# A change to a kernel

A Trainium2 kernel in Tile for eight cores. Each change is traced through the code before it is run; then its result is given, and at the end why.

## The inputs

From the reference program:

~~~python
kernel_name = 'mk_hybrid_d1_jaxref_r8_71bbf6'
~~~

The reference program's inputs, by name, type and shape, before any split over the cores:

~~~text
L0_attn_a_in_features: bfloat16 [8, 512, 128]
L0_attn_a_w_q: bfloat16 [1024, 128]
L0_attn_a_w_k: bfloat16 [1024, 128]
L0_attn_a_w_v: bfloat16 [1024, 128]
L0_attn_a_w_o: bfloat16 [128, 1024]
L0_attn_b_Wq: bfloat16 [16, 128, 64]
L0_attn_b_Wk: bfloat16 [16, 128, 64]
L0_attn_b_Wv: bfloat16 [16, 128, 64]
L0_attn_b_Wo: bfloat16 [1024, 128]
L0_attn_b_gamma: bfloat16 [128]
L0_attn_b_beta: bfloat16 [128]
L0_ffn_Win: bfloat16 [128, 64]
L0_ffn_bin_: bfloat16 [64]
L0_ffn_W1: bfloat16 [64, 16]
L0_ffn_b1: bfloat16 [64, 16]
L0_ffn_W2: bfloat16 [64, 16]
L0_ffn_b2: bfloat16 [64]
L0_ffn_Wout: bfloat16 [64, 128]
L0_ffn_bout: bfloat16 [128]
~~~

## The kernel

This version passes the check below.

~~~python
import heapq
from concourse import bass, mybir
F32 = mybir.dt.float32
BF16 = mybir.dt.bfloat16
ACT = mybir.ActivationFunctionType
ALU = mybir.AluOpType
ENG = mybir.EngineType
AX = mybir.AxisListType.X
def input_shard_spec():
    cores = ("core_a", "core_b", "hbm")
    return {
        "L0_attn_a_in_features": (cores, None, None),
        "L0_attn_b_Wq": (cores, None, None),
        "L0_attn_b_Wk": (cores, None, None),
    }
PE_COL = 0.55
LAT = {"PE": 190, "DVE": 130, "ACT": 150, "POOL": 170, "DMA": 0}
def c_pe(cols, n=1):
    return {"PE": max(cols * PE_COL, 27.0 * n)}
def dve_ps(n):
    return 66 + n / 0.96
def act_ps(n):
    return 51 + 0.833 * n
class Op:
    __slots__ = ("cost", "fn", "reads", "writes", "take", "give", "bias", "deps", "succ", "prio", "eng", "end", "idx", "start", "after", "name", "ready0")
    def __init__(self, name, cost, fn, reads, writes, take, give, bias, ready0):
        self.name, self.cost, self.fn, self.reads, self.writes = name, cost, fn, reads, writes
        self.take, self.give, self.bias, self.ready0 = take, give, bias, ready0
        self.deps, self.succ, self.after = set(), [], set()
class Plan:
    def __init__(self):
        self.ops = []
    def op(self, name, cost, fn, r=(), w=(), take=None, give=None, bias=0.0, ready=0.0):
        o = Op(name, cost, fn, tuple(r), tuple(w), take, give, bias, ready)
        self.ops.append(o)
        return o
    def schedule(self, slots, caps):
        last_w, readers = {}, {}
        for i, o in enumerate(self.ops):
            o.idx = i
            for k in o.reads:
                if k in last_w:
                    o.deps.add(last_w[k])
                readers.setdefault(k, []).append(o)
            for k in o.writes:
                if k in last_w:
                    o.deps.add(last_w[k])
                for q in readers.pop(k, ()):
                    if q is not o:
                        o.deps.add(q)
                last_w[k] = o
            o.deps.discard(o)
            for d in o.deps:
                d.succ.append(o)
        for o in reversed(self.ops):
            c = min(o.cost.values())
            o.prio = c + max([s.prio + 160 for s in o.succ], default=0.0)
        free = {kind: [(0.0, s) for s in ids] for kind, ids in slots.items()}
        last_give = {}
        held, place = {}, {}
        count = {}
        tfree = {"PE": 0.0, "DVE": 0.0, "ACT": 0.0, "POOL": 0.0, "DMA": 0.0}
        pend = {o.idx: len(o.deps) for o in self.ops}
        avail = [o for o in self.ops if not o.deps]
        order = []
        left = len(self.ops)
        while left:
            best = None
            for o in avail:
                base = o.ready0
                slot = None
                if o.take:
                    tag, kind = o.take
                    cap = caps.get(tag.split(".")[0])
                    if not free[kind] or (cap and count.get(tag.split(".")[0], 0) >= cap):
                        continue
                    slot = min(free[kind])
                    base = max(base, slot[0])
                for e, c in o.cost.items():
                    t = base
                    for d in o.deps:
                        lat = 0 if (d.eng == e and e in ("PE", "POOL")) else LAT[d.eng]
                        if d.end + lat > t:
                            t = d.end + lat
                    t = max(t, tfree[e])
                    key = (t, -(o.prio - o.bias), t + c)
                    if best is None or key < best[0]:
                        best = (key, o, e, c, slot, t)
            assert best is not None, ("stuck", [o.name for o in avail][:20], held)
            _, o, e, c, slot, t = best
            o.start, o.end, o.eng = t, t + c, e
            tfree[e] = t + c
            if o.take:
                tag, kind = o.take
                free[kind].remove(slot)
                held[tag] = (kind, slot[1])
                place[tag] = slot[1]
                if slot[1] in last_give:
                    o.after.add(last_give[slot[1]])
                g = tag.split(".")[0]
                count[g] = count.get(g, 0) + 1
            if o.give:
                kind, s = held.pop(o.give)
                free[kind].append((o.end + 60, s))
                last_give[s] = o
                count[o.give.split(".")[0]] -= 1
            order.append((t, o, e))
            avail.remove(o)
            left -= 1
            for s in o.succ:
                pend[s.idx] -= 1
                if not pend[s.idx]:
                    avail.append(s)
        return order, place, max(o.end for o in self.ops)
    def emission(self, order):
        queues = {e: [] for e in ("DMA", "ACT", "DVE", "POOL", "PE")}
        n = 0
        for _, o, e in order:
            queues[e].append(o)
            n += 1
        done, pos, out = set(), {e: 0 for e in queues}, []
        while len(out) < n:
            for e, q in queues.items():
                if pos[e] < len(q) and all(d.idx in done for d in q[pos[e]].deps | q[pos[e]].after):
                    o = q[pos[e]]
                    pos[e] += 1
                    done.add(o.idx)
                    out.append(o)
                    break
            else:
                raise AssertionError("no order")
        return out
class Slots:
    def __init__(self):
        self.tiles, self.place = {}, {}
    def __call__(self, tag):
        return self.tiles[self.place[tag]]
def kernel(tc, ins, outs):
    nc = tc.nc
    x_in = ins["L0_attn_a_in_features"]
    out = outs[0]
    plan, ps = Plan(), Slots()
    op = plan.op
    V, A, G, T = nc.vector, nc.scalar, nc.gpsimd, nc.tensor
    with (
        tc.sbuf_pool(name="const", bufs=1) as cp,
        tc.psum_pool(name="ps", bufs=1) as pp,
    ):
        def sb(name, shape, dt=BF16):
            return cp.tile(shape, dt, name=name)
        for i in range(2):
            ps.tiles["S%d" % i] = pp.tile([128, 1024], F32, name="psS%d" % i)
        for i in range(4):
            ps.tiles["M%d" % i] = pp.tile([128, 512], F32, name="psM%d" % i)
        ff = lambda n: ins["L0_ffn_" + n]
        x0 = sb("x0", [128, 4, 128])
        wqa, wka, wva = (sb(n, [128, 8, 128]) for n in ("wqa", "wka", "wva"))
        woa = sb("woa", [128, 1024])
        wqb, wkb = sb("wqb", [128, 2, 64]), sb("wkb", [128, 2, 64])
        win1, w1bc = sb("win1", [128, 64]), sb("w1bc", [128, 1024])
        wout = sb("wout", [128, 128])
        w2, b1row, win0 = sb("w2", [128, 8]), sb("b1row", [1, 1024]), sb("win0", [128, 64])
        binrow, b2, bout = sb("binrow", [1, 64]), sb("b2", [128, 1]), sb("bout", [1, 128])
        wvb, wob = sb("wvb", [128, 16, 64]), sb("wob", [128, 8, 128])
        gam, bet = sb("gam", [128, 128]), sb("bet", [128, 128])
        sy, sc = nc.sync.dma_start, nc.scalar.dma_start
        sy(out=x0[:], in_=x_in[0].rearrange("(t p) d -> p t d", p=128))
        sc(out=wqa[:], in_=ins["L0_attn_a_w_q"][:, :].rearrange("(p c) i -> p c i", p=128))
        sy(out=wka[:], in_=ins["L0_attn_a_w_k"][:, :].rearrange("(p c) i -> p c i", p=128))
        sc(out=woa[:], in_=ins["L0_attn_a_w_o"][:, :])
        sy(out=wva[:], in_=ins["L0_attn_a_w_v"][:, :].rearrange("(p c) i -> p c i", p=128))
        sy(out=wqb[:], in_=ins["L0_attn_b_Wq"][:, :, :].rearrange("h d e -> d h e"))
        sy(out=wkb[:], in_=ins["L0_attn_b_Wk"][:, :, :].rearrange("h d e -> d h e"))
        sy(out=w1bc[:], in_=ff("W1")[:, :].rearrange("m h -> (m h)").partition_broadcast(128))
        sy(out=win1[:], in_=ff("Win")[:, :])
        sy(out=win0[:], in_=ff("Win")[0, :].partition_broadcast(128))
        sy(out=binrow[:], in_=ff("bin_")[:].unsqueeze(0))
        sy(out=b1row[:], in_=ff("b1")[:, :].rearrange("m h -> (m h)").unsqueeze(0))
        sy(out=w2[:], in_=ff("W2")[:, :].rearrange("m (k c) -> (m k) c", k=2))
        for k in range(2):
            sy(out=wout[k::2, :], in_=ff("Wout")[:, :])
        for k in range(2):
            sy(out=b2[k::2, :], in_=ff("b2")[:].unsqueeze(1))
        sy(out=bout[:], in_=ff("bout")[:].unsqueeze(0))
        sy(out=wvb[:], in_=ins["L0_attn_b_Wv"][:, :, :].rearrange("h d e -> d h e"))
        sy(out=wob[:], in_=ins["L0_attn_b_Wo"][:, :].rearrange("(c p) d -> p c d", p=128))
        sy(out=bet[:], in_=ins["L0_attn_b_beta"][:].partition_broadcast(128))
        sy(out=gam[:], in_=ins["L0_attn_b_gamma"][:].partition_broadcast(128))
        nc.scalar.preload_act_table_set("natural_log_exp_and_others")
        ident = sb("ident", [128, 128])
        dummy = sb("dummy", [128, 512])
        epst = sb("epst", [128, 2], F32)
        vb = sb("vb", [128, 4, 132])
        va = sb("va", [128, 4, 16, 65])
        one1 = sb("one1", [1, 128])
        V.memset(dummy[:], 0.0)
        V.memset(ident[:], 1.0)
        G.affine_select(ident[:], ident[:], pattern=[[1, 128]], compare_op=ALU.is_equal, fill=0.0, base=0, channel_multiplier=-1)
        V.memset(epst[:, 0:1], 1e-5)
        V.memset(epst[:, 1:2], 1e-3)
        V.memset(vb[:, :, 128:129], 1.0)
        V.memset(va[:, :, :, 64:65], 1.0)
        V.memset(one1[:], 1.0)
        xnT1, tq = sb("xnT1", [128, 512]), sb("tq", [128, 512])
        x1, x2, x3 = (sb(n, [128, 4, 128], F32) for n in ("x1", "x2", "x3"))
        x4 = sb("x4", [128, 4, 128])
        lsum = sb("lsum", [128, 68], F32)
        xn3 = sb("xn3", [128, 4, 128])
        xnT2, xnT3, xnT4 = (sb(n, [128, 512]) for n in ("xnT2", "xnT3", "xnT4"))
        x2b = sb("x2b", [128, 4, 128], F32)
        ah = sb("ah", [128, 16, 128])
        amat, bmat = sb("amat", [128, 128]), sb("bmat", [128, 128])
        woT = sb("woT", [128, 8, 128])
        w2o, winc = sb("w2o", [128, 8, 128]), sb("winc", [128, 8, 64, 2])
        cb = sb("cb", [128, 128], F32)
        wind = sb("wind", [128, 64])
        w2s, g0 = sb("w2s", [128, 8], F32), sb("g0", [128, 128])
        def cols(t):
            return slice(t * 128, t * 128 + 128)
        def bf(tag, n):
            return ps(tag)[:, 0 : (n + 1) // 2].bitcast(BF16)
        def evac(name, tag, dst, src, n, r, w, bias=0.0, give=True, eng=("DVE", "ACT"), half=False):
            cost = {}
            if "DVE" in eng:
                cost["DVE"] = dve_ps(n / 2 if half else n)
            if "ACT" in eng:
                cost["ACT"] = act_ps(n)
            op(name, cost, lambda e: (V.tensor_copy if e == "DVE" else A.copy)(dst(), src()), r, w, give=tag if give else None, bias=bias)
        def ln(name, x, xk, ts, which=0, bias=0.0, bf_src=False, xn=None, xnT=None, one=False):
            n = len(ts)
            st, mv = sb("st_" + name, [128, n, 6], F32), sb("mv_" + name, [128, n, 2], F32)
            lg, rs = sb("lg_" + name, [128, n], F32), sb("rs_" + name, [128, n], F32)
            k = lambda s: s + "_" + name
            for j, t in enumerate(ts):
                op(k("stats"), {"DVE": 202}, lambda e, j=j, t=t: V.bn_stats(st[:, j, :], x[:, t, :]), [xk(t)], [k("st%d" % j)], bias=bias, ready=2450 if bf_src else 0)
                op(k("aggr"), {"DVE": 75}, lambda e, j=j: V.bn_aggr(mv[:, j, :], st[:, j, :]), [k("st%d" % j)], [k("mv%d" % j)], bias=bias)
            op(k("ln"), {"ACT": 188}, lambda e: A.activation(lg[:], mv[:, :, 1], ACT.Ln, bias=epst[:, which : which + 1]), [k("mv%d" % j) for j in range(n)], [k("lg")], bias=bias)
            op(k("rs"), {"ACT": 95}, lambda e: A.activation(rs[:], lg[:], ACT.Exp, scale=-0.5), [k("lg")], [k("rs")], bias=bias)
            if xnT is None:
                return mv, rs
            if xn is None:
                xn = sb("xn_" + name, [128, 4, 128])
            f0 = 0
            if one:
                f0 = 1
                for t in ts:
                    G.memset(xn[:, t, 0:1], 1.0)
            tag = "mm." + k("pt")
            for j, t in enumerate(ts):
                op(k("xn"), {"DVE": 225 if bf_src else 257}, lambda e, j=j, t=t: V.tensor_scalar(xn[:, t, f0:], x[:, t, f0:], mv[:, j, 0:1], rs[:, j : j + 1], ALU.subtract, ALU.mult),
                   [xk(t), k("mv%d" % j), k("rs")], [k("xn%d" % t)], bias=bias)
            for j, t in enumerate(ts):
                op(k("tr"), c_pe(128), lambda e, j=j, t=t: T.transpose(bf(tag, n * 128)[:, cols(j)], xn[:, t, :], ident[:]), [k("xn%d" % t)] + [k("pt0")] * (j > 0), [k("pt%d" % j)], take=(tag, "M") if j == 0 else None, bias=bias)
            evac(k("xnT"), tag, lambda: xnT[:, ts[0] * 128 : (ts[-1] + 1) * 128], lambda: bf(tag, n * 128), n * 128, [k("pt%d" % j) for j in range(n)], [k("xnT%d" % t) for t in ts], bias=bias, half=True)
        def fold_a():
            def f(e):
                for c in range(8):
                    T.matmul(ps("mm.pa")[:, :128], lhsT=wqa[:, c, :], rhs=wka[:, c, :], start=c == 0, stop=c == 7)
            op("pa", c_pe(1024), f, [], ["pa"], take=("mm.pa", "M"), ready=4300)
            evac("amat", "mm.pa", lambda: amat[:], lambda: ps("mm.pa")[:, :128], 128, ["pa"], ["amat"])
        def fold_v():
            wov = woa[:].rearrange("o (p c) -> o p c", c=8)
            def f(e):
                for c in range(8):
                    T.transpose(bf("mm.pw", 1024)[:, cols(c)], wov[:, :, c], ident[:])
            op("pw", c_pe(1024), f, [], ["pw"], take=("mm.pw", "M"), ready=5200)
            evac("woT", "mm.pw", lambda: woT[:].rearrange("p c j -> p (c j)"), lambda: bf("mm.pw", 1024), 1024, ["pw"], ["woT"], half=True)
            def f2(e):
                for c in range(8):
                    T.matmul(ps("mm.pb")[:, :128], lhsT=wva[:, c, :], rhs=woT[:, c, :], start=c == 0, stop=c == 7)
            op("pb", c_pe(1024), f2, ["woT"], ["pb"], take=("mm.pb", "M"), ready=6000)
            evac("bmat", "mm.pb", lambda: bmat[:], lambda: ps("mm.pb")[:, :128], 128, ["pb"], ["bmat"])
        def fold_b(bias):
            ahm = sb("ahm", [128, 2, 128])
            for src, nme in ((wqb, "wqT"), (wkb, "wkT")):
                dst = sb(nme, [128, 128])
                tag = "mm." + nme
                op("tr_" + nme, c_pe(128), lambda e, tag=tag, src=src: T.transpose(bf(tag, 128), src[:].rearrange("p h e -> p (h e)"), ident[:]), [], ["p" + nme], take=(tag, "M"), bias=bias, ready=7600)
                evac(nme, tag, lambda dst=dst: dst[:], lambda tag=tag: bf(tag, 128), 128, ["p" + nme], [nme], bias=bias, half=True)
                if nme == "wqT":
                    wqT = dst
                else:
                    wkT = dst
            for h in range(2):
                r = slice(64 * h, 64 * h + 64)
                tag = "mm.pah%d" % h
                op("pah", c_pe(128), lambda e, r=r, tag=tag: T.matmul(ps(tag)[:, :128], lhsT=wqT[r, :], rhs=wkT[r, :], start=True, stop=True), ["wqT", "wkT"], ["pah%d" % h], take=(tag, "M"), bias=bias)
                evac("ahm", tag, lambda h=h: ahm[:, h, :], lambda tag=tag: ps(tag)[:, :128], 128, ["pah%d" % h], ["ahm%d" % h], bias=bias)
            def f(e):
                with tc.collective(replica_groups=[list(range(8))], shared_outs=[ah[:]], sems=1) as cc:
                    (recv,) = cc.sems
                    cc.remote_dma_broadcast_einops(ah[:].rearrange("p (r h) j -> p r (h j)", r=8), ahm[:].rearrange("p h j -> p (h j)"), remote_sem=recv, repeat="R p f -> S p R f")
                    cc.wait_inc(recv, 16, acquire=[ah[:]])
            op("send_ah", {"POOL": 500}, f, ["ahm0", "ahm1"], ["ahs"], bias=bias)
            op("recv_ah", {"DMA": 2300}, lambda e: None, ["ahs"], ["ah"], bias=bias)
        def ffn_weights(bias):
            rd = 9000
            op("wind", {"DVE": 100}, lambda e: V.tensor_tensor(wind[:], win1[:], win0[:], ALU.subtract), [], ["wind"], bias=bias, ready=rd)
            op("wind0", {"DVE": 80}, lambda e: V.tensor_copy(wind[0:1, :], binrow[:]), ["wind"], ["wind"], bias=bias, ready=rd + 500)
            op("winc", {"POOL": 2330}, lambda e: G.tensor_tensor(winc[:], wind[:].unsqueeze(1).unsqueeze(3).to_broadcast([128, 8, 64, 2]), w1bc[:].rearrange("p (m k c) -> p c m k", k=2, c=8), ALU.mult), ["wind"], ["winc"], bias=bias)
            op("winc0", {"DVE": 1140}, lambda e: V.tensor_tensor(winc[0:1], winc[0:1], b1row[:].rearrange("p (m k c) -> p c m k", k=2, c=8), ALU.add), ["winc"], ["winc"], bias=bias)
            op("w2s", {"DVE": 70}, lambda e: V.tensor_copy(w2s[:], w2[:]), [], ["w2s"], bias=bias, ready=rd + 1500)
            op("w2o", {"POOL": 1850}, lambda e: G.tensor_tensor(w2o[:], wout[:].unsqueeze(1).to_broadcast([128, 8, 128]), w2s[:].unsqueeze(2).to_broadcast([128, 8, 128]), ALU.mult), ["w2s"], ["w2o"], bias=bias, ready=rd + 2500)
            op("g0", {"DVE": 135}, lambda e: V.tensor_scalar(g0[:], b2[:].to_broadcast([128, 128]), 0.5, None, ALU.mult), [], ["g0"], bias=bias, ready=rd + 5000)
            def f(e):
                T.matmul(ps("mm.pcb")[:, :128], lhsT=g0[:], rhs=wout[:], start=True, stop=False)
                T.matmul(ps("mm.pcb")[:, :128], lhsT=one1[:], rhs=bout[:], start=False, stop=True)
            op("pcb", c_pe(256), f, ["g0"], ["pcb"], take=("mm.pcb", "M"), bias=bias)
            evac("cb", "mm.pcb", lambda: cb[:], lambda: ps("mm.pcb")[:, :128], 128, ["pcb"], ["cb"], bias=bias)
        def ffn(name, x, xk, xnT, xnk, t, dst, dk, bias=0.0):
            k = lambda s: s + "_" + name
            xc, h = sb("xc_" + name, [128, 128], F32), sb("h_" + name, [128, 8, 128])
            op(k("xc"), {"POOL": 409}, lambda e: G.tensor_tensor(xc[:], x[:, t, :], cb[:], ALU.add), [xk, "cb"], [k("xc")], bias=bias + 600)
            tu = "S." + k("u")
            u = lambda: ps(tu)[:].rearrange("p (c q) -> p c q", q=128)
            def fu(e, cs):
                for c in cs:
                    T.matmul(u()[:, c, :], lhsT=winc[:, c].rearrange("p m k -> p (m k)"), rhs=xnT[:, cols(t)], start=True, stop=True)
            def f2(e):
                for c in range(8):
                    T.matmul(ps("mm." + k("pf"))[:, :128], lhsT=h[:, c, :], rhs=w2o[:, c, :], start=c == 0, stop=c == 7)
            hv = lambda c0, c1: h[:, c0:c1, :].rearrange("p c q -> p (c q)")
            op(k("u0"), c_pe(512), lambda e: fu(e, range(4)), [xnk, "winc"], [k("u0")], take=(tu, "S"), bias=bias)
            op(k("u1"), c_pe(512), lambda e: fu(e, range(4, 8)), [xnk, "winc", k("u0")], [k("u1")], bias=bias)
            op(k("h0"), {"DVE": 602}, lambda e: V.tensor_scalar(hv(0, 4), ps(tu)[:, 0:512], 0.0, None, ALU.max), [k("u0")], [k("h0")], bias=bias)
            op(k("h1"), {"ACT": 478}, lambda e: A.activation(hv(4, 8), ps(tu)[:, 512:1024], ACT.Relu), [k("u1"), k("h0")], [k("h1")], give=tu, bias=bias)
            op(k("pf"), c_pe(1024), f2, [k("h0"), k("h1"), "w2o"], [k("pf")], take=("mm." + k("pf"), "M"), bias=bias)
            op(k("dst"), {"DVE": 200}, lambda e: V.tensor_tensor(dst[:, t, :], ps("mm." + k("pf"))[:, :128], xc[:], ALU.add), [k("pf"), k("xc")], [dk], give="mm." + k("pf"), bias=bias)
        def proj_a(ts):
            n = len(ts)
            cs = slice(ts[0] * 128, (ts[-1] + 1) * 128)
            xk = ["xnT%d_l1_%d" % (t, ts[0]) for t in ts]
            q, v = "mm.ptq%d" % ts[0], "mm.pvb%d" % ts[0]
            op("ptq", c_pe(n * 128), lambda e: T.matmul(ps(q)[:, : n * 128], lhsT=amat[:], rhs=xnT1[:, cs], start=True, stop=True), xk + ["amat"], [q], take=(q, "M"))
            evac("tq", q, lambda: tq[:, cs], lambda: ps(q)[:, : n * 128], n * 128, [q], ["tq%d" % t for t in ts])
            def f(e):
                for j, t in enumerate(ts):
                    T.matmul(ps(v)[:, cols(j)], lhsT=xnT1[:, cols(t)], rhs=bmat[:], start=True, stop=True)
            op("pvb", c_pe(n * 128), f, xk + ["bmat"], [v], take=(v, "M"))
            evac("vb", v, lambda: vb[:, ts[0] : ts[0] + n, 0:128], lambda: ps(v)[:, : n * 128].rearrange("p (t j) -> p t j", j=128), n * 128, [v], ["vb%d" % t for t in ts])
        def attn_a(t, bias):
            w = (t + 1) * 128
            ts_, tp = "S.a%d" % t, "pv.a%d" % t
            pe = sb("pea_%d" % t, [128, 4, 128])
            l1 = ["xnT%d_l1_%d" % (kt, 2 * (kt // 2)) for kt in range(t + 1)]
            def f(e):
                for kt in range(t + 1):
                    T.matmul(ps(ts_)[:, cols(kt)], lhsT=xnT1[:, cols(kt)], rhs=tq[:, cols(t)], start=True, stop=True)
            def f2(e):
                for kt in range(t + 1):
                    T.matmul(ps(tp)[:, 0:129], lhsT=pe[:, kt, :], rhs=vb[:, kt, 0:129], start=kt == 0, stop=kt == t)
            k = lambda s: "%sa%d" % (s, t)
            op(k("s"), c_pe(w), f, l1 + ["tq%d" % t], [k("s")], take=(ts_, "S"), bias=bias)
            op(k("exp"), {"ACT": act_ps(w)}, lambda e: A.activation(pe[:, 0 : t + 1, :].rearrange("p a q -> p (a q)"), ps(ts_)[:, :w], ACT.Exp, scale=1.0 / 32.0), [k("s")], [k("pe")], give=ts_, bias=bias)
            op(k("mask"), {"POOL": 238}, lambda e: G.affine_select(pe[:, t, :], pe[:, t, :], pattern=[[1, 128]], compare_op=ALU.is_ge, fill=0.0, base=0, channel_multiplier=-1), [k("pe")], [k("pe")], bias=bias)
            op(k("pv"), c_pe((t + 1) * 129), f2, [k("pe")] + ["vb%d" % kt for kt in range(t + 1)], [k("pv")], take=(tp, "M"), bias=bias)
            op(k("rcp"), {"DVE": 71}, lambda e: V.reciprocal(lsum[:, 64 + t : 65 + t], ps(tp)[:, 128:129]), [k("pv")], [k("rcp")], bias=bias)
            op(k("x1"), {"DVE": 263}, lambda e: V.scalar_tensor_tensor(x1[:, t, :], ps(tp)[:, 0:128], lsum[:, 64 + t : 65 + t], x0[:, t, :], ALU.mult, ALU.add), [k("rcp")], ["x1_%d" % t], give=tp, bias=bias)
        thb = [sb("th%d" % t, [128, 16, 128]) for t in range(4)]
        def proj_b(t, bias):
            xk = "xnT%d_l3_%d" % (t, t)
            op("x2b%d" % t, {"POOL": 381}, lambda e: G.tensor_tensor(x2b[:, t, :], x2[:, t, :], bet[:], ALU.add), ["x2_%d" % t], ["x2b%d" % t], bias=bias + 6000)
            th = thb[t]
            for q4 in range(4):
                tag = "mm.th%d_%d" % (t, q4)
                def f(e, q4=q4, tag=tag):
                    for c in range(4):
                        T.matmul(ps(tag)[:, cols(c)], lhsT=ah[:, q4 * 4 + c, :], rhs=xnT3[:, cols(t)], start=True, stop=True)
                op("pth", c_pe(512), f, [xk, "ah"], [tag], take=(tag, "M"), bias=bias)
                evac("th", tag, lambda q4=q4: th[:, q4 * 4 : q4 * 4 + 4, :].rearrange("p h q -> p (h q)"), lambda tag=tag: ps(tag)[:], 512, [tag], ["th%d_%d" % (t, q4)], bias=bias)
            for hf in range(2):
                tag = "mm.va%d_%d" % (t, hf)
                op("pva", c_pe(512), lambda e, hf=hf, tag=tag: T.matmul(ps(tag)[:], lhsT=xnT3[:, cols(t)], rhs=wvb[:, hf * 8 : hf * 8 + 8, :].rearrange("p h e -> p (h e)"), start=True, stop=True), [xk], [tag], take=(tag, "M"), bias=bias)
                evac("va", tag, lambda hf=hf: va[:, t, hf * 8 : hf * 8 + 8, 0:64], lambda tag=tag: ps(tag)[:].rearrange("p (h e) -> p h e", e=64), 512, [tag], ["va%d_%d" % (t, hf)], bias=bias)
        PVG = [(0, 6), (6, 12), (12, 16)]
        def attn_b(t, bias):
            th = thb[t]
            blocks = [(q4, kt) for q4 in range(4) for kt in range(t, -1, -1)]
            pexp = sb("pexp%d" % t, [128, 4 * (t + 1), 512])
            loc = {}
            for b0 in range(0, len(blocks), 2):
                tag = "S.b%d_%d" % (t, b0)
                def f(e, b0=b0, tag=tag):
                    for u in range(2):
                        q4, kt = blocks[b0 + u]
                        T.matmul(ps(tag)[:, u * 512 : u * 512 + 512], lhsT=xnT3[:, cols(kt)], rhs=th[:, q4 * 4 : q4 * 4 + 4, :].rearrange("p h q -> p (h q)"), start=True, stop=True)
                bl = blocks[b0 : b0 + 2]
                op("s" + tag, c_pe(1024), f, ["th%d_%d" % (t, q4) for q4, _ in bl] + ["xnT%d_l3_%d" % (kt, kt) for _, kt in bl], [tag], take=(tag, "S"), bias=bias)
                op("e" + tag, {"ACT": 904}, lambda e, b0=b0, tag=tag: A.activation(pexp[:, b0 : b0 + 2, :].rearrange("p a q -> p (a q)"), ps(tag)[:], ACT.Exp, scale=0.125), [tag], ["p%d_%d_%d" % (t, q4, kt) for q4, kt in bl], give=tag, bias=bias)
                for u in range(2):
                    q4, kt = blocks[b0 + u]
                    loc[(q4, kt)] = b0 + u
                    if kt == t:
                        pk = "p%d_%d_%d" % (t, q4, kt)
                        def m(e, i=b0 + u):
                            dg = pexp[:, i, :].rearrange("p (h q) -> p h q", q=128)
                            G.affine_select(dg, dg, pattern=[[0, 4], [1, 128]], compare_op=ALU.is_ge, fill=0.0, base=0, channel_multiplier=-1)
                        op("m" + tag, {"POOL": 579}, m, [pk], [pk], bias=bias)
            ctx, ctxT = sb("ctx%d" % t, [128, 16, 64]), sb("ctxT%d" % t, [128, 8, 128])
            tpy = "py.%d" % t
            k = lambda s, i="": "%s%d_b%s" % (s, t, i)
            for gi, (h0, h1) in enumerate(PVG):
                n = h1 - h0
                tag = "pv.b%d_%d" % (t, gi)
                def f(e, h0=h0, h1=h1, tag=tag):
                    for h in range(h0, h1):
                        for kt in range(t + 1):
                            T.matmul(ps(tag)[:, (h - h0) * 65 : (h - h0) * 65 + 65], lhsT=pexp[:, loc[(h // 4, kt)], (h % 4) * 128 : (h % 4) * 128 + 128], rhs=va[:, kt, h, :], start=kt == 0, stop=kt == t)
                q4s = sorted({h // 4 for h in range(h0, h1)})
                hfs = sorted({h // 8 for h in range(h0, h1)})
                op("pv" + tag, c_pe(n * (t + 1) * 65, n * (t + 1)), f, ["p%d_%d_%d" % (t, q4, kt) for q4 in q4s for kt in range(t + 1)] + ["va%d_%d" % (kt, hf) for hf in hfs for kt in range(t + 1)], [k("pv", gi)], take=(tag, "M"), bias=bias)
                pv3 = lambda n=n, tag=tag: ps(tag)[:, 0 : n * 65].rearrange("p (h e) -> p h e", e=65)
                rl = lsum[:, t * 16 + h0 : t * 16 + h1]
                op("rc" + tag, {"DVE": 96}, lambda e, rl=rl, pv3=pv3: V.reciprocal(rl, pv3()[:, :, 64]), [k("pv", gi)], [k("rl", gi)], bias=bias)
                op("cx" + tag, {"DVE": dve_ps(n * 64)}, lambda e, rl=rl, pv3=pv3, h0=h0, h1=h1, n=n: V.tensor_tensor(ctx[:, h0:h1, :], pv3()[:, :, 0:64], rl.unsqueeze(2).to_broadcast([128, n, 64]), ALU.mult), [k("rl", gi)], [k("cx", gi)], give=tag, bias=bias)
                c0, c1 = h0 // 2, h1 // 2
                tt = "mm.ct%d_%d" % (t, gi)
                def f3(e, c0=c0, c1=c1, tt=tt):
                    for c in range(c0, c1):
                        T.transpose(bf(tt, 512)[:, cols(c - c0)], ctx[:, 2 * c : 2 * c + 2, :].rearrange("p h e -> p (h e)"), ident[:])
                op("tr" + tt, c_pe((c1 - c0) * 128), f3, [k("cx", gi)], [tt], take=(tt, "M"), bias=bias)
                evac("ctxT", tt, lambda c0=c0, c1=c1: ctxT[:, c0:c1, :].rearrange("p c q -> p (c q)"), lambda c0=c0, c1=c1, tt=tt: bf(tt, 512)[:, : (c1 - c0) * 128], (c1 - c0) * 128, [tt], [k("ctxT", gi)], bias=bias, half=True)
            def f4(e):
                for c in range(8):
                    T.matmul(ps("mm." + tpy)[:, :128], lhsT=ctxT[:, c, :], rhs=wob[:, c, :], start=c == 0, stop=c == 7)
            op("py%d" % t, c_pe(1024), f4, [k("ctxT", i) for i in range(3)], [tpy], take=("mm." + tpy, "M"), bias=bias)
            y = sb("y%d" % t, [128, 1, 128], F32)
            op("y%d" % t, {"DVE": 202}, lambda e: V.tensor_tensor(y[:, 0, :], ps("mm." + tpy)[:, :128], xn3[:, t, :], ALU.add), [tpy, "xn%d_l3_%d" % (t, t)], [k("y")], give="mm." + tpy, bias=bias)
            nm = "y%d" % t
            mv, rs = ln(nm, y, lambda _: k("y"), [0], which=1, bias=bias)
            yg = sb("yg%d" % t, [128, 128], F32)
            op("yg%d" % t, {"DVE": 263}, lambda e: V.scalar_tensor_tensor(yg[:], y[:, 0, :], mv[:, 0, 0:1], gam[:], ALU.subtract, ALU.mult), [k("y"), "mv0_" + nm], [k("yg")], bias=bias)
            op("x3%d" % t, {"DVE": 263}, lambda e: V.scalar_tensor_tensor(x3[:, t, :], yg[:], rs[:, 0:1], x2b[:, t, :], ALU.mult, ALU.add), [k("yg"), "rs_" + nm, "x2b%d" % t], ["x3_%d" % t], bias=bias)
        def gather(t0, n, bias=0.0):
            every = sb("every%d" % t0, [128, 8, n * 128])
            def f(e):
                mine = x4[:, t0 : t0 + n, :].rearrange("p t f -> p (t f)")
                with tc.collective(replica_groups=[list(range(8))], shared_outs=[every[:]], sems=1) as cc:
                    (recv,) = cc.sems
                    cc.remote_dma_broadcast_einops(every[:], mine, remote_sem=recv, repeat="R p f -> S p R f")
                    cc.wait_inc(recv, 16, acquire=[every[:]])
                for j in range(n):
                    t = t0 + j
                    sy(out=out[:, t * 128 : t * 128 + 128, :].rearrange("b p d -> p b d"), in_=every[:, :, cols(j)])
            op("gather%d" % t0, {"POOL": 500}, f, ["x4_%d" % t for t in range(t0, t0 + n)], ["every%d" % t0], bias=bias)
        TB = 3000.0
        ln("l1_0", x0, lambda t: "x0", [0, 1], bf_src=True, xnT=xnT1)
        ln("l1_2", x0, lambda t: "x0", [2, 3], bf_src=True, xnT=xnT1, bias=500)
        fold_a()
        fold_v()
        proj_a([0, 1])
        proj_a([2, 3])
        ffn_weights(0.0)
        fold_b(0.0)
        for t in range(4):
            bz = t * TB
            attn_a(t, bz)
            ln("l2_%d" % t, x1, lambda t: "x1_%d" % t, [t], bias=bz, xnT=xnT2, one=True)
            ffn("f1_%d" % t, x1, "x1_%d" % t, xnT2, "xnT%d_l2_%d" % (t, t), t, x2, "x2_%d" % t, bias=bz)
            ln("l3_%d" % t, x2, lambda t: "x2_%d" % t, [t], bias=bz, xn=xn3, xnT=xnT3)
            proj_b(t, bz)
            attn_b(t, bz)
            ln("l4_%d" % t, x3, lambda t: "x3_%d" % t, [t], bias=bz, xnT=xnT4, one=True)
            ffn("f2_%d" % t, x3, "x3_%d" % t, xnT4, "xnT%d_l4_%d" % (t, t), t, x4, "x4_%d" % t, bias=bz)
        gather(0, 2)
        gather(2, 1)
        gather(3, 1)
        order, place, span = plan.schedule({"S": ["S0", "S1"], "M": ["M0", "M1", "M2", "M3"]}, {"pv": 2})
        ps.place = place
        with tc.manual_schedule(engines={ENG.PE, ENG.DVE, ENG.Activation, ENG.Pool}):
            for o in plan.emission(order):
                o.fn(o.eng)
~~~

## The check

Each version is built for the chip and then run in the instruction-level simulator with its race detector on. The run must end, and the outputs must be finite and agree with the reference within bounds. A version can fail by a data race, a semaphore race, a deadlock, NaN or inf, wrong values, a read of memory that it has not written, or a refusal by the build. The simulator fills memory that was never written with NaN and refuses most reads of bytes that still belong to an earlier tile. Tile gives a tile its slot at its first write; tiles of one tag take their slots in the order in which the code first writes them, while other ready work may be reordered; a deadlock over slots is found when the kernel is built.

## Change 1, to the kernel above

~~~diff
--- before.py
+++ after.py
@@ -148,9 +148,7 @@
     ):
         def sb(name, shape, dt=BF16):
             return cp.tile(shape, dt, name=name)
-        for i in range(2):
-            ps.tiles["S%d" % i] = pp.tile([128, 1024], F32, name="psS%d" % i)
-        for i in range(4):
+        for i in range(8):
             ps.tiles["M%d" % i] = pp.tile([128, 512], F32, name="psM%d" % i)
         ff = lambda n: ins["L0_ffn_" + n]
         x0 = sb("x0", [128, 4, 128])
@@ -158,44 +156,46 @@
         woa = sb("woa", [128, 1024])
         wqb, wkb = sb("wqb", [128, 2, 64]), sb("wkb", [128, 2, 64])
         win1, w1bc = sb("win1", [128, 64]), sb("w1bc", [128, 1024])
-        wout = sb("wout", [128, 128])
+        wout, wout2 = sb("wout", [64, 128]), sb("wout2", [128, 128])
         w2, b1row, win0 = sb("w2", [128, 8]), sb("b1row", [1, 1024]), sb("win0", [128, 64])
-        binrow, b2, bout = sb("binrow", [1, 64]), sb("b2", [128, 1]), sb("bout", [1, 128])
+        binrow, b2, bout = sb("binrow", [1, 64]), sb("b2", [64, 1]), sb("bout", [1, 128])
         wvb, wob = sb("wvb", [128, 16, 64]), sb("wob", [128, 8, 128])
         gam, bet = sb("gam", [128, 128]), sb("bet", [128, 128])
         sy, sc = nc.sync.dma_start, nc.scalar.dma_start
+        wv3 = lambda n: ins["L0_attn_a_w_" + n][:, :].rearrange("(p c) i -> p c i", p=128)
+        hde = lambda n: ins["L0_attn_b_W" + n][:, :, :].rearrange("h d e -> d h e")
         sy(out=x0[:], in_=x_in[0].rearrange("(t p) d -> p t d", p=128))
-        sc(out=wqa[:], in_=ins["L0_attn_a_w_q"][:, :].rearrange("(p c) i -> p c i", p=128))
-        sy(out=wka[:], in_=ins["L0_attn_a_w_k"][:, :].rearrange("(p c) i -> p c i", p=128))
+        sc(out=wqb[:], in_=hde("q"))
+        sy(out=wkb[:], in_=hde("k"))
+        sc(out=wqa[:], in_=wv3("q"))
+        sy(out=wka[:], in_=wv3("k"))
+        nc.scalar.preload_act_table_set("natural_log_exp_and_others")
         sc(out=woa[:], in_=ins["L0_attn_a_w_o"][:, :])
-        sy(out=wva[:], in_=ins["L0_attn_a_w_v"][:, :].rearrange("(p c) i -> p c i", p=128))
-        sy(out=wqb[:], in_=ins["L0_attn_b_Wq"][:, :, :].rearrange("h d e -> d h e"))
-        sy(out=wkb[:], in_=ins["L0_attn_b_Wk"][:, :, :].rearrange("h d e -> d h e"))
-        sy(out=w1bc[:], in_=ff("W1")[:, :].rearrange("m h -> (m h)").partition_broadcast(128))
+        sy(out=wva[:], in_=wv3("v"))
+        sc(out=w1bc[:], in_=ff("W1")[:, :].rearrange("m h -> (m h)").partition_broadcast(128))
         sy(out=win1[:], in_=ff("Win")[:, :])
         sy(out=win0[:], in_=ff("Win")[0, :].partition_broadcast(128))
         sy(out=binrow[:], in_=ff("bin_")[:].unsqueeze(0))
         sy(out=b1row[:], in_=ff("b1")[:, :].rearrange("m h -> (m h)").unsqueeze(0))
+        sy(out=wout[:], in_=ff("Wout")[:, :])
         sy(out=w2[:], in_=ff("W2")[:, :].rearrange("m (k c) -> (m k) c", k=2))
-        for k in range(2):
-            sy(out=wout[k::2, :], in_=ff("Wout")[:, :])
-        for k in range(2):
-            sy(out=b2[k::2, :], in_=ff("b2")[:].unsqueeze(1))
+        sy(out=b2[:], in_=ff("b2")[:].unsqueeze(1))
         sy(out=bout[:], in_=ff("bout")[:].unsqueeze(0))
-        sy(out=wvb[:], in_=ins["L0_attn_b_Wv"][:, :, :].rearrange("h d e -> d h e"))
+        sy(out=wvb[:], in_=hde("v"))
+        sy(out=bet[:], in_=ins["L0_attn_b_beta"][:].partition_broadcast(128))
         sy(out=wob[:], in_=ins["L0_attn_b_Wo"][:, :].rearrange("(c p) d -> p c d", p=128))
-        sy(out=bet[:], in_=ins["L0_attn_b_beta"][:].partition_broadcast(128))
         sy(out=gam[:], in_=ins["L0_attn_b_gamma"][:].partition_broadcast(128))
-        nc.scalar.preload_act_table_set("natural_log_exp_and_others")
         ident = sb("ident", [128, 128])
         dummy = sb("dummy", [128, 512])
         epst = sb("epst", [128, 2], F32)
         vb = sb("vb", [128, 4, 132])
         va = sb("va", [128, 4, 16, 65])
         one1 = sb("one1", [1, 128])
+        V.memset(ident[:], 1.0)
         V.memset(dummy[:], 0.0)
-        V.memset(ident[:], 1.0)
         G.affine_select(ident[:], ident[:], pattern=[[1, 128]], compare_op=ALU.is_equal, fill=0.0, base=0, channel_multiplier=-1)
+        dup = sb("dup", [64, 64, 2])
+        V.tensor_copy(dup[:], ident[0:64, 0:64].unsqueeze(2).to_broadcast([64, 64, 2]))
         V.memset(epst[:, 0:1], 1e-5)
         V.memset(epst[:, 1:2], 1e-3)
         V.memset(vb[:, :, 128:129], 1.0)
@@ -214,7 +214,7 @@
         w2o, winc = sb("w2o", [128, 8, 128]), sb("winc", [128, 8, 64, 2])
         cb = sb("cb", [128, 128], F32)
         wind = sb("wind", [128, 64])
-        w2s, g0 = sb("w2s", [128, 8], F32), sb("g0", [128, 128])
+        w2s, g0 = sb("w2s", [128, 8], F32), sb("g0", [64, 128])
         def cols(t):
             return slice(t * 128, t * 128 + 128)
         def bf(tag, n):
@@ -247,7 +247,7 @@
                     G.memset(xn[:, t, 0:1], 1.0)
             tag = "mm." + k("pt")
             for j, t in enumerate(ts):
-                op(k("xn"), {"DVE": 225 if bf_src else 257}, lambda e, j=j, t=t: V.tensor_scalar(xn[:, t, f0:], x[:, t, f0:], mv[:, j, 0:1], rs[:, j : j + 1], ALU.subtract, ALU.mult),
+                op(k("xn"), {"DVE": 225} if bf_src else {"DVE": 257, "POOL": 590}, lambda e, j=j, t=t: (G if e == "POOL" else V).tensor_scalar(xn[:, t, f0:], x[:, t, f0:], mv[:, j, 0:1], rs[:, j : j + 1], ALU.subtract, ALU.mult),
                    [xk(t), k("mv%d" % j), k("rs")], [k("xn%d" % t)], bias=bias)
             for j, t in enumerate(ts):
                 op(k("tr"), c_pe(128), lambda e, j=j, t=t: T.transpose(bf(tag, n * 128)[:, cols(j)], xn[:, t, :], ident[:]), [k("xn%d" % t)] + [k("pt0")] * (j > 0), [k("pt%d" % j)], take=(tag, "M") if j == 0 else None, bias=bias)
@@ -300,8 +300,10 @@
             op("winc", {"POOL": 2330}, lambda e: G.tensor_tensor(winc[:], wind[:].unsqueeze(1).unsqueeze(3).to_broadcast([128, 8, 64, 2]), w1bc[:].rearrange("p (m k c) -> p c m k", k=2, c=8), ALU.mult), ["wind"], ["winc"], bias=bias)
             op("winc0", {"DVE": 1140}, lambda e: V.tensor_tensor(winc[0:1], winc[0:1], b1row[:].rearrange("p (m k c) -> p c m k", k=2, c=8), ALU.add), ["winc"], ["winc"], bias=bias)
             op("w2s", {"DVE": 70}, lambda e: V.tensor_copy(w2s[:], w2[:]), [], ["w2s"], bias=bias, ready=rd + 1500)
-            op("w2o", {"POOL": 1850}, lambda e: G.tensor_tensor(w2o[:], wout[:].unsqueeze(1).to_broadcast([128, 8, 128]), w2s[:].unsqueeze(2).to_broadcast([128, 8, 128]), ALU.mult), ["w2s"], ["w2o"], bias=bias, ready=rd + 2500)
-            op("g0", {"DVE": 135}, lambda e: V.tensor_scalar(g0[:], b2[:].to_broadcast([128, 128]), 0.5, None, ALU.mult), [], ["g0"], bias=bias, ready=rd + 5000)
+            op("w2o", {"POOL": 1850}, lambda e: G.tensor_tensor(w2o[:], wout2[:].unsqueeze(1).to_broadcast([128, 8, 128]), w2s[:].unsqueeze(2).to_broadcast([128, 8, 128]), ALU.mult), ["w2s", "wout2"], ["w2o"], bias=bias)
+            op("pwo", c_pe(128), lambda e: T.matmul(ps("mm.pwo")[:, :128], lhsT=dup[:].rearrange("p m k -> p (m k)"), rhs=wout[:], start=True, stop=True), [], ["pwo"], take=("mm.pwo", "M"), bias=bias, ready=rd + 1200)
+            evac("wout2", "mm.pwo", lambda: wout2[:], lambda: ps("mm.pwo")[:, :128], 128, ["pwo"], ["wout2"], bias=bias)
+            op("g0", {"DVE": 135}, lambda e: V.tensor_scalar(g0[:], b2[:].to_broadcast([64, 128]), 1.0, None, ALU.mult), [], ["g0"], bias=bias, ready=rd + 5000)
             def f(e):
                 T.matmul(ps("mm.pcb")[:, :128], lhsT=g0[:], rhs=wout[:], start=True, stop=False)
                 T.matmul(ps("mm.pcb")[:, :128], lhsT=one1[:], rhs=bout[:], start=False, stop=True)
@@ -311,19 +313,25 @@
             k = lambda s: s + "_" + name
             xc, h = sb("xc_" + name, [128, 128], F32), sb("h_" + name, [128, 8, 128])
             op(k("xc"), {"POOL": 409}, lambda e: G.tensor_tensor(xc[:], x[:, t, :], cb[:], ALU.add), [xk, "cb"], [k("xc")], bias=bias + 600)
-            tu = "S." + k("u")
-            u = lambda: ps(tu)[:].rearrange("p (c q) -> p c q", q=128)
-            def fu(e, cs):
-                for c in cs:
-                    T.matmul(u()[:, c, :], lhsT=winc[:, c].rearrange("p m k -> p (m k)"), rhs=xnT[:, cols(t)], start=True, stop=True)
+            tu = ["mm." + k("u%d" % i) for i in range(2)]
+            def fu(e, i):
+                for c in range(4 * i, 4 * i + 4):
+                    T.matmul(ps(tu[i])[:, cols(c - 4 * i)], lhsT=winc[:, c].rearrange("p m k -> p (m k)"), rhs=xnT[:, cols(t)], start=True, stop=True)
             def f2(e):
                 for c in range(8):
                     T.matmul(ps("mm." + k("pf"))[:, :128], lhsT=h[:, c, :], rhs=w2o[:, c, :], start=c == 0, stop=c == 7)
             hv = lambda c0, c1: h[:, c0:c1, :].rearrange("p c q -> p (c q)")
-            op(k("u0"), c_pe(512), lambda e: fu(e, range(4)), [xnk, "winc"], [k("u0")], take=(tu, "S"), bias=bias)
-            op(k("u1"), c_pe(512), lambda e: fu(e, range(4, 8)), [xnk, "winc", k("u0")], [k("u1")], bias=bias)
-            op(k("h0"), {"DVE": 602}, lambda e: V.tensor_scalar(hv(0, 4), ps(tu)[:, 0:512], 0.0, None, ALU.max), [k("u0")], [k("h0")], bias=bias)
-            op(k("h1"), {"ACT": 478}, lambda e: A.activation(hv(4, 8), ps(tu)[:, 512:1024], ACT.Relu), [k("u1"), k("h0")], [k("h1")], give=tu, bias=bias)
+            op(k("u0"), c_pe(512), lambda e: fu(e, 0), [xnk, "winc"], [k("u0")], take=(tu[0], "M"), bias=bias)
+            op(k("u1"), c_pe(512), lambda e: fu(e, 1), [xnk, "winc"], [k("u1")], take=(tu[1], "M"), bias=bias)
+            def relu(i):
+                def f(e):
+                    if e == "DVE":
+                        V.tensor_scalar(hv(4 * i, 4 * i + 4), ps(tu[i])[:], 0.0, None, ALU.max)
+                    else:
+                        A.activation(hv(4 * i, 4 * i + 4), ps(tu[i])[:], ACT.Relu)
+                op(k("h%d" % i), {"DVE": 598, "ACT": 478}, f, [k("u%d" % i)], [k("h%d" % i)], give=tu[i], bias=bias)
+            relu(0)
+            relu(1)
             op(k("pf"), c_pe(1024), f2, [k("h0"), k("h1"), "w2o"], [k("pf")], take=("mm." + k("pf"), "M"), bias=bias)
             op(k("dst"), {"DVE": 200}, lambda e: V.tensor_tensor(dst[:, t, :], ps("mm." + k("pf"))[:, :128], xc[:], ALU.add), [k("pf"), k("xc")], [dk], give="mm." + k("pf"), bias=bias)
         def proj_a(ts):
@@ -350,7 +358,7 @@
                 for kt in range(t + 1):
                     T.matmul(ps(tp)[:, 0:129], lhsT=pe[:, kt, :], rhs=vb[:, kt, 0:129], start=kt == 0, stop=kt == t)
             k = lambda s: "%sa%d" % (s, t)
-            op(k("s"), c_pe(w), f, l1 + ["tq%d" % t], [k("s")], take=(ts_, "S"), bias=bias)
+            op(k("s"), c_pe(w), f, l1 + ["tq%d" % t], [k("s")], take=(ts_, "M"), bias=bias)
             op(k("exp"), {"ACT": act_ps(w)}, lambda e: A.activation(pe[:, 0 : t + 1, :].rearrange("p a q -> p (a q)"), ps(ts_)[:, :w], ACT.Exp, scale=1.0 / 32.0), [k("s")], [k("pe")], give=ts_, bias=bias)
             op(k("mask"), {"POOL": 238}, lambda e: G.affine_select(pe[:, t, :], pe[:, t, :], pattern=[[1, 128]], compare_op=ALU.is_ge, fill=0.0, base=0, channel_multiplier=-1), [k("pe")], [k("pe")], bias=bias)
             op(k("pv"), c_pe((t + 1) * 129), f2, [k("pe")] + ["vb%d" % kt for kt in range(t + 1)], [k("pv")], take=(tp, "M"), bias=bias)
@@ -378,24 +386,17 @@
             blocks = [(q4, kt) for q4 in range(4) for kt in range(t, -1, -1)]
             pexp = sb("pexp%d" % t, [128, 4 * (t + 1), 512])
             loc = {}
-            for b0 in range(0, len(blocks), 2):
-                tag = "S.b%d_%d" % (t, b0)
-                def f(e, b0=b0, tag=tag):
-                    for u in range(2):
-                        q4, kt = blocks[b0 + u]
-                        T.matmul(ps(tag)[:, u * 512 : u * 512 + 512], lhsT=xnT3[:, cols(kt)], rhs=th[:, q4 * 4 : q4 * 4 + 4, :].rearrange("p h q -> p (h q)"), start=True, stop=True)
-                bl = blocks[b0 : b0 + 2]
-                op("s" + tag, c_pe(1024), f, ["th%d_%d" % (t, q4) for q4, _ in bl] + ["xnT%d_l3_%d" % (kt, kt) for _, kt in bl], [tag], take=(tag, "S"), bias=bias)
-                op("e" + tag, {"ACT": 904}, lambda e, b0=b0, tag=tag: A.activation(pexp[:, b0 : b0 + 2, :].rearrange("p a q -> p (a q)"), ps(tag)[:], ACT.Exp, scale=0.125), [tag], ["p%d_%d_%d" % (t, q4, kt) for q4, kt in bl], give=tag, bias=bias)
-                for u in range(2):
-                    q4, kt = blocks[b0 + u]
-                    loc[(q4, kt)] = b0 + u
-                    if kt == t:
-                        pk = "p%d_%d_%d" % (t, q4, kt)
-                        def m(e, i=b0 + u):
-                            dg = pexp[:, i, :].rearrange("p (h q) -> p h q", q=128)
-                            G.affine_select(dg, dg, pattern=[[0, 4], [1, 128]], compare_op=ALU.is_ge, fill=0.0, base=0, channel_multiplier=-1)
-                        op("m" + tag, {"POOL": 579}, m, [pk], [pk], bias=bias)
+            for i, (q4, kt) in enumerate(blocks):
+                tag, pk = "S.b%d_%d" % (t, i), "p%d_%d_%d" % (t, q4, kt)
+                loc[(q4, kt)] = i
+                op("s" + tag, c_pe(512), lambda e, q4=q4, kt=kt, tag=tag: T.matmul(ps(tag)[:], lhsT=xnT3[:, cols(kt)], rhs=th[:, q4 * 4 : q4 * 4 + 4, :].rearrange("p h q -> p (h q)"), start=True, stop=True),
+                   ["th%d_%d" % (t, q4), "xnT%d_l3_%d" % (kt, kt)], [tag], take=(tag, "M"), bias=bias)
+                op("e" + tag, {"ACT": 478}, lambda e, i=i, tag=tag: A.activation(pexp[:, i, :], ps(tag)[:], ACT.Exp, scale=0.125), [tag], [pk], give=tag, bias=bias)
+                if kt == t:
+                    def m(e, i=i):
+                        dg = pexp[:, i, :].rearrange("p (h q) -> p h q", q=128)
+                        G.affine_select(dg, dg, pattern=[[0, 4], [1, 128]], compare_op=ALU.is_ge, fill=0.0, base=0, channel_multiplier=-1)
+                    op("m" + tag, {"POOL": 579}, m, [pk], [pk], bias=bias)
             ctx, ctxT = sb("ctx%d" % t, [128, 16, 64]), sb("ctxT%d" % t, [128, 8, 128])
             tpy = "py.%d" % t
             k = lambda s, i="": "%s%d_b%s" % (s, t, i)
@@ -443,6 +444,11 @@
                     t = t0 + j
                     sy(out=out[:, t * 128 : t * 128 + 128, :].rearrange("b p d -> p b d"), in_=every[:, :, cols(j)])
             op("gather%d" % t0, {"POOL": 500}, f, ["x4_%d" % t for t in range(t0, t0 + n)], ["every%d" % t0], bias=bias)
+        def warm(n, ready, w=512):
+            for i in range(n):
+                tag = "warm.%d_%d" % (ready, i)
+                op("warm", {"PE": w / 1.2 if ready < 4000 else w / 1.95}, lambda e, tag=tag: T.matmul(ps(tag)[:, :w], lhsT=dummy[:, :128], rhs=dummy[:, :w], start=True, stop=True), [], [tag], take=(tag, "M"), give=tag, bias=1e9, ready=ready)
+        warm(8, 500)
         TB = 3000.0
         ln("l1_0", x0, lambda t: "x0", [0, 1], bf_src=True, xnT=xnT1)
         ln("l1_2", x0, lambda t: "x0", [2, 3], bf_src=True, xnT=xnT1, bias=500)
@@ -465,7 +471,7 @@
         gather(0, 2)
         gather(2, 1)
         gather(3, 1)
-        order, place, span = plan.schedule({"S": ["S0", "S1"], "M": ["M0", "M1", "M2", "M3"]}, {"pv": 2})
+        order, place, span = plan.schedule({"M": ["M%d" % i for i in range(8)]}, {"S": 4, "pv": 2, "warm": 1})
         ps.place = place
         with tc.manual_schedule(engines={ENG.PE, ENG.DVE, ENG.Activation, ENG.Pool}):
             for o in plan.emission(order):
~~~

### Trace

1. The diff, hunk by hunk.
- PSUM: two [128,1024] F32 "S" tiles and four [128,512] "M" tiles become eight [128,512] "M" tiles.
- Loads: `wout` shrinks to [64,128], `wout2` [128,128] is new, `b2` is [64,1]. DMAs are reordered through `wv3` and `hde`; `wqb` and `w1bc` move to the ACT queue; the table preload moves up.
- Constants: the `ident` and `dummy` memsets swap; `dup` [64,64,2] is copied from `ident`; `g0` is [64,128].
- `ln`: `xn` may run on POOL when the source is not bf16.
- `ffn_weights`: `w2o` reads `wout2`; new `pwo` matmul and evacuation; `g0` factor 0.5 becomes 1.0.
- `ffn`: one two-bank tag becomes `tu[0]`, `tu[1]`; each relu may take DVE or ACT.
- `attn_a`: kind "M". `attn_b`: one block per op instead of pairs.
- `warm`: eight dummy matmuls. `schedule`: one kind with eight slots, caps S 4, pv 2, warm 1.

2. PSUM space. Old: 2 x 4096 + 4 x 2048 = 16384 bytes per partition. New: 8 x 2048 = 16384. The Trainium skill (PSUM) gives 8 banks of 2 KiB, so it fits exactly. Does any view exceed 512 columns? `attn_a` uses w = (t+1)*128, 512 at t=3. `bf("mm.pw", 1024)` takes 512 F32 columns viewed as 1024 BF16. The pv groups use at most 6*65 = 390. All fit one bank. SBUF grows by 256 bytes for `wout2` and 256 for `dup`, a small growth.

3. Loads. `wv3("q")` yields `L0_attn_a_w_q` with the old rearrange; k and v likewise. `hde("q")` yields `L0_attn_b_Wq`. Every old load still appears: x0, wqb, wkb, wqa, wka, woa, wva, w1bc, win1, win0, binrow, b1row, wout, w2, b2, bout, wvb, bet, wob, gam. Does any reader still want rows 64..127 of `wout` or `b2`? Readers of `wout` are `pwo` (rhs, 64 rows) and `pcb` (rhs, 64 rows); `b2` is read only by `g0`, [64,128]. None does. The DMAs precede all readers in program order, so Tile's access tracking orders them.

4. `dup`. `V.tensor_copy(dup[:], ident[0:64, 0:64].unsqueeze(2)...)` stands after the affine_select that finishes `ident`. dup[p,m,k] = 1 if p == m. As lhsT "p (m k)" it is [64,128], and lhsT.T @ wout gives row 2m+k = Wout[m]. The old layout was `wout[k::2, :]` = Wout, so partition 2m+k also held Wout[m]. `w2` is "(m k) c", the same partition order. Multiplying bf16 by 1 and adding zeros gives exact values, and the evacuation to BF16 loses nothing.

5. Is `wout2` written before `w2o` reads it? `pwo` takes "mm.pwo", writes key "pwo"; `evac("wout2", ...)` writes key "wout2" and gives the slot; but in the code `w2o` is declared before both, and `schedule` builds dependencies in list order: `if k in last_w: o.deps.add(last_w[k])`. At the diff, the `w2o` line with reads ["w2s", "wout2"] comes before the `op("pwo", ...)` line and the evac line. So when `w2o` is visited, "wout2" is not in `last_w`; no RAW edge forms. Instead `readers["wout2"]` holds `w2o`, and the evac, which writes "wout2", does `for q in readers.pop(k, ())` and gets `w2o` as its dependency.

6. What follows from that edge? The evac of `wout2` must be scheduled after `w2o`. `emission` requires `all(d.idx in done for d in ...deps)`, so `w2o`'s instruction is emitted before the copy into `wout2`. `w2o` waits only on `w2s`. The only writer of `wout2` anywhere is that evac; no DMA or memset touches it. Hence on every schedule, the Pool `tensor_tensor` reads `wout2[:]` before any instruction has written it. Tile follows the emitted order and sees the later copy as write-after-read.

7. How does that show? `wout2` is a tile from `cp` that has had no write. Tile gives a tile its slot at first write, so a read of a tile that has none is an unwritten read, whether it is met at build or in the simulator. If the read were let through, the fill is NaN and `w2o`, then `pf`, x2 and everything after would be NaN. The check names a read of memory not written as its own failure, and this read is met before any NaN product could be consumed downstream.

8. `g0` and `pcb`. Formerly 128 rows held each b2[m] twice, times 0.5; now 64 rows times 1.0: the same sum. K=64 then K=1 for bout, both at row 0, M=128, start then accumulate. Right.

9. POOL `xn`. `x1`, `x2`, `x3`, `mv`, `rs`, `xn` are SBUF, so the ban on GpSimd touching PSUM is not hit; work is partition-local, so the skill's warning about Q7 cores reading another core's partitions does not apply. The lambda chooses G only for "POOL".

10. `ffn`. `u0` and `u1` own separate slots; each relu is the single reader and gives its slot. Columns `cols(c - 4*i)` run 0..511 for both i. `attn_b`, t=3: 16 blocks, i = 0..15, `pexp` has 16 rows; `loc[(q4,kt)] = i`; `m` follows `e` through `pk`, and pv reads the last writer. Closures bind i, tag, q4, kt by default. Sound.

11. `warm`: take and give in one op, so `held` is set and popped; count returns to 0; the next taker gets the `after` edge. `dummy` is memset first. Slot deadlock: each holder's release chain needs no slot, except `dst` through `xc` and `cb`, which needs `pcb`; at most four first-ffn `pf` holders cannot fill eight slots. The selection order is itself a topological order, so emission finishes.

12. Weighing. The slot, bank and collective changes close. The reversed declaration of `w2o` against `pwo` and its evac is certain on every schedule: `wout2` is read before its only write. The nearest alternative is NaN, if the read itself were not refused; a refusal at build for a tile without a slot is also conceivable but describes the same read. The forecast is a read of unwritten memory.

Verdict before the run: it reads memory that it has not written, or goes out of bounds (chance of passing: 3 in 100).

### Result

The version read memory that it had not written, or went out of bounds.

~~~text
concourse.bass_interp.WorkerFailure: Worker process crashed during simulation: 1 (exit code 1), 2 (exit code 1), 4 (exit code 1), 5 (exit code 1), 6 (exit code 1), 7 (exit code 1)
Worker 1 raised RuntimeError: Attempt to read data for sbuf tensor wout2_118 (id: 16) accessed memory that's uninitialized
(The other workers' errors are in this exception's `raised`, and on stderr.)
~~~

## Trying a fix

Steps 5 and 6 already found the fault. The message's `wout2_118` is the tile `wout2`: its reader `w2o` is declared before `pwo` and `evac("wout2", ...)`, so the only write is emitted behind the read. The repair declares `w2o` after that evacuation, which turns the edge around.

~~~diff
--- before.py
+++ after.py
@@ -301,7 +301,7 @@
             op("winc0", {"DVE": 1140}, lambda e: V.tensor_tensor(winc[0:1], winc[0:1], b1row[:].rearrange("p (m k c) -> p c m k", k=2, c=8), ALU.add), ["winc"], ["winc"], bias=bias)
             op("w2s", {"DVE": 70}, lambda e: V.tensor_copy(w2s[:], w2[:]), [], ["w2s"], bias=bias, ready=rd + 1500)
-            op("w2o", {"POOL": 1850}, lambda e: G.tensor_tensor(w2o[:], wout2[:].unsqueeze(1).to_broadcast([128, 8, 128]), w2s[:].unsqueeze(2).to_broadcast([128, 8, 128]), ALU.mult), ["w2s", "wout2"], ["w2o"], bias=bias)
             op("pwo", c_pe(128), lambda e: T.matmul(ps("mm.pwo")[:, :128], lhsT=dup[:].rearrange("p m k -> p (m k)"), rhs=wout[:], start=True, stop=True), [], ["pwo"], take=("mm.pwo", "M"), bias=bias, ready=rd + 1200)
             evac("wout2", "mm.pwo", lambda: wout2[:], lambda: ps("mm.pwo")[:, :128], 128, ["pwo"], ["wout2"], bias=bias)
+            op("w2o", {"POOL": 1850}, lambda e: G.tensor_tensor(w2o[:], wout2[:].unsqueeze(1).to_broadcast([128, 8, 128]), w2s[:].unsqueeze(2).to_broadcast([128, 8, 128]), ALU.mult), ["w2s", "wout2"], ["w2o"], bias=bias)
             op("g0", {"DVE": 135}, lambda e: V.tensor_scalar(g0[:], b2[:].to_broadcast([64, 128]), 1.0, None, ALU.mult), [], ["g0"], bias=bias, ready=rd + 5000)
             def f(e):
~~~

With `w2o` declared last of the three, `last_w` holds the evacuation when `w2o` is visited, so `emission` places the copy into `wout2` first. `w2o` still precedes every `pf` in the list. No tile, slot or byte is added. The remaining risk is a second fault: a stuck slot choice among the eight M tiles, or the Pool `tensor_scalar` in `ln`. Both look sound from the code. Chance of passing: 88 in 100.

The patched version passed the check.

The run confirms that the read of `wout2` now follows its write, and the values agree within bounds; the patched version was not run on a chip. The patch cures the fault and adds only the wait of `w2o` for the data that it reads. Every part of the change is kept. The eight "M" slots, named as a risk, passed together with the patch. Whether `schedule` put any `tensor_scalar` of `ln` on Pool, the other named risk, is not printed, and no run tested either alone.

## Why change 1 failed

By the kernel's code, `schedule` makes a read-after-write edge only from a writer declared above the reader. Before the change `w2o` read `wout`, whose DMAs were issued before any op of the plan was emitted, so it needed no such edge. A chip would be harmed too (not run): `w2o` would be built from whatever bytes SBUF held, and `pf` uses it as its rhs.

The trace in hindsight. The forecast was right, and by the right cause. Steps 5 and 6 decided it, and both hold.

One phrase is wrong, and the forecast does not rest on it: step 12 says that the "collective changes close", but no line of the diff changes a collective and no step checks one.

Step 7 left open whether the build or the simulator would meet the read; the message settles that the simulation refused it.

To carry over. When a change adds a producer to a plan whose edges come from one walk over the declared ops, check that the producer is declared above every op that must read what it writes; if it is declared below such an op, the edge turns round.
